# First hand-synchronised version of a pre-norm decoder layer: linear recurrence, masked cross-attention and a top-k gated feed-forward, software-pipelined over groups of four batches

A Trainium2 kernel in raw Bass, reviewed for correctness before it was run.

## The reference

~~~python
import numpy as np
import jax
import jax.numpy as jnp
def _softmax(x, axis=-1):
    return jax.nn.softmax(x, axis=axis)
def _gelu(x):
    return jax.nn.gelu(x, approximate=True)
def _silu(x):
    return jax.nn.silu(x)
def _sigmoid(x):
    return jax.nn.sigmoid(x)
def _layernorm(x, axis=-1, eps=1e-05):
    m = jnp.mean(x, axis=axis, keepdims=True)
    v = jnp.var(x, axis=axis, keepdims=True)
    return (x - m) / jnp.sqrt(v + eps)
def _scatter_add(tgt, idx, src, axis=0):
    return tgt.at[idx].add(src)
def _segment_sum(src, seg, n):
    return jax.ops.segment_sum(src, seg, n)
kernel_name = 'mk_decoder_preln_d1_seqx_r8_5a7c8f'
def setup_inputs(seed: int=0):
    np.random.seed(seed)
    _w = jnp.asarray
    def _rec_inputs():
        import jax
        import jax.numpy as jnp
        _rk = jax.random.key(seed)
        x = -0.0003929 + 0.9999 * jax.random.normal(jax.random.fold_in(_rk, 1), (64, 128, 128), jnp.float32)
        _lenS = 128 - jax.random.randint(jax.random.fold_in(_rk, 7), (64,), 0, max(1, 128 // 4) + 1, jnp.int32)
        _lenS2 = 120 - jax.random.randint(jax.random.fold_in(_rk, 8), (64,), 0, max(1, 120 // 4) + 1, jnp.int32)
        _ctx_1024P = jax.random.normal(jax.random.fold_in(_rk, 11), (64, 16, 128), jnp.float32)
        _ctx_1024c = jax.random.dirichlet(jax.random.fold_in(_rk, 511), 0.3 * jnp.ones((16,), jnp.float32), (64, 120))
        _ctx_1024t = jnp.einsum('bsk,bkd->bsd', _ctx_1024c, _ctx_1024P)
        _ctx_1024t = _ctx_1024t * jax.lax.rsqrt(jnp.mean(jnp.square(_ctx_1024t)) + 1e-12) * 0.953939
        ctx_1024 = -1.39393e-06 + 0.999914 * (_ctx_1024t + 0.3 * jax.random.normal(jax.random.fold_in(_rk, 611), (64, 120, 128), jnp.float32))
        _validS = jnp.arange(128)[None, :] < _lenS[:, None]
        _validS2 = jnp.arange(120)[None, :] < _lenS2[:, None]
        _causal = jnp.tril(jnp.ones((128, 128), dtype=bool))
        mask_BxS2_ik0 = jnp.where(jnp.broadcast_to(_validS2[:, :], (64, 120)), 0, 1).astype(jnp.int32)
        return (x, ctx_1024, mask_BxS2_ik0)
    x, ctx_1024, mask_BxS2_ik0 = _rec_inputs()
    def _L0_attn_setup():
        import jax, jax.numpy as jnp
        import numpy as np
        DIM = 128
        B, T = (4, 1024)
        key = jax.random.key(seed)
        ks = jax.random.split(key, 5)
        scale = 1.0 / np.sqrt(DIM)
        x = jax.random.normal(ks[0], (B, T, DIM), dtype=jnp.float32)
        w_in = jax.random.uniform(ks[1], (DIM, DIM), jnp.float32, -scale, scale)
        b_in = jax.random.uniform(ks[2], (DIM,), jnp.float32, -scale, scale)
        a = jnp.zeros((DIM,), jnp.float32)
        b = jnp.ones((DIM,), jnp.float32)
        w_out = jax.random.uniform(ks[3], (DIM, DIM), jnp.float32, -scale, scale)
        b_out = jax.random.uniform(ks[4], (DIM,), jnp.float32, -scale, scale)
        return {'x': x, 'w_in': w_in, 'b_in': b_in, 'a': a, 'b': b, 'w_out': w_out, 'b_out': b_out}
    _L0_attn_all = _L0_attn_setup()
    _L0_attn_in = {k: v for k, v in _L0_attn_all.items() if k in ('w_in', 'b_in', 'a', 'b', 'w_out', 'b_out')}
    del _L0_attn_all
    def _L0_xattn_setup():
        import jax, jax.numpy as jnp
        import numpy as np
        B, P, Q, H = (8, 256, 64, 128)
        key = jax.random.key(seed)
        k1, k2, k3, k4, k5 = jax.random.split(key, 5)
        passage = jax.random.normal(k1, (B, P, H), dtype=jnp.float32)
        question = jax.random.normal(k2, (B, Q, H), dtype=jnp.float32)
        q_mask = jax.random.randint(k3, (B, Q), 0, 2, dtype=jnp.int32)
        bound = 1.0 / np.sqrt(H)
        map_W = jax.random.uniform(k4, (H, H), jnp.float32, -bound, bound)
        map_b = jax.random.uniform(k5, (H,), jnp.float32, -bound, bound)
        return {'passage': passage, 'question': question, 'q_mask': q_mask, 'map_W': map_W, 'map_b': map_b}
    _L0_xattn_all = _L0_xattn_setup()
    _L0_xattn_in = {k: v for k, v in _L0_xattn_all.items() if k in ('map_W', 'map_b')}
    del _L0_xattn_all
    def _L0_ffn_setup():
        import jax, jax.numpy as jnp
        import numpy as np
        CAPACITY_RATIO = 0.75
        key = jax.random.key(seed)
        k1, k2, k3 = jax.random.split(key, 3)
        B, L, D = (4, 1024, 128)
        x = jax.random.normal(k1, (B, L, D), dtype=jnp.float32)
        w_router = jax.random.normal(k2, (D,), dtype=jnp.float32) * 0.02
        w_block = jax.random.normal(k3, (D, D), dtype=jnp.float32) * 0.02
        return {'x': x, 'w_router': w_router, 'w_block': w_block}
    _L0_ffn_all = _L0_ffn_setup()
    _L0_ffn_in = {k: v for k, v in _L0_ffn_all.items() if k in ('w_router', 'w_block')}
    del _L0_ffn_all
    return {'x': x, 'ctx_1024': ctx_1024, 'mask_BxS2_ik0': mask_BxS2_ik0, 'L0_attn_w_in': _L0_attn_in['w_in'], 'L0_attn_b_in': _L0_attn_in['b_in'], 'L0_attn_a': _L0_attn_in['a'], 'L0_attn_b': _L0_attn_in['b'], 'L0_attn_w_out': _L0_attn_in['w_out'], 'L0_attn_b_out': _L0_attn_in['b_out'], 'L0_xattn_map_W': _L0_xattn_in['map_W'], 'L0_xattn_map_b': _L0_xattn_in['map_b'], 'L0_ffn_w_router': _L0_ffn_in['w_router'], 'L0_ffn_w_block': _L0_ffn_in['w_block']}
def reference(x, ctx_1024, mask_BxS2_ik0, L0_attn_w_in, L0_attn_b_in, L0_attn_a, L0_attn_b, L0_attn_w_out, L0_attn_b_out, L0_xattn_map_W, L0_xattn_map_b, L0_ffn_w_router, L0_ffn_w_block):
    import jax
    import jax.numpy as jnp
    def _L0_attn_ref(x, w_in, b_in, a, b, w_out, b_out):
        import jax, jax.numpy as jnp
        import numpy as np
        DIM = 128
        B, T = (4, 1024)
        h = jnp.einsum('btd,ed->bte', x, w_in) + b_in
        A = jax.nn.sigmoid(a)
        def step(state, h_t):
            state = A * state + b * h_t
            return (state, state)
        init = jnp.zeros_like(h[:, 0])
        _, ys = jax.lax.scan(step, init, jnp.swapaxes(h, 0, 1))
        y = jnp.swapaxes(ys, 0, 1)
        return jnp.einsum('btd,ed->bte', y, w_out) + b_out
    def _L0_xattn_ref(passage, question, q_mask, map_W, map_b):
        import jax, jax.numpy as jnp
        import numpy as np
        B, P, Q, H = (8, 256, 64, 128)
        scores = jnp.einsum('bph,bqh->bpq', passage, question)
        mask = q_mask.astype(scores.dtype)[:, None, :]
        a = jax.nn.softmax(scores * mask, axis=-1) * mask
        alpha = a / (jnp.sum(a, axis=-1, keepdims=True) + 1e-13)
        out = jnp.einsum('bpq,bqh->bph', alpha, question)
        return jax.nn.relu(jnp.einsum('bph,oh->bpo', out, map_W) + map_b)
    def _L0_ffn_ref(x, w_router, w_block):
        import jax, jax.numpy as jnp
        import numpy as np
        CAPACITY_RATIO = 0.75
        B, L, D = x.shape
        k = max(1, int(L * CAPACITY_RATIO))
        scores = jnp.einsum('bld,d->bl', x, w_router)
        _, top_idx = jax.lax.top_k(scores, k)
        selected = jnp.take_along_axis(x, top_idx[:, :, None], axis=1)
        processed = jax.nn.gelu(jnp.einsum('bkd,de->bke', selected, w_block))
        batch_idx = jnp.arange(B)[:, None]
        out = x.at[batch_idx, top_idx].set(processed)
        return out
    x = x + _L0_attn_ref(_layernorm(x, axis=-1), L0_attn_w_in, L0_attn_b_in, L0_attn_a, L0_attn_b, L0_attn_w_out, L0_attn_b_out)
    x = x + _L0_xattn_ref(_layernorm(x, axis=-1), ctx_1024, mask_BxS2_ik0, L0_xattn_map_W, L0_xattn_map_b)
    x = x + _L0_ffn_ref(_layernorm(x, axis=-1), L0_ffn_w_router, L0_ffn_w_block)
    return x
_drawn_inputs = setup_inputs
def setup_inputs(seed=0):
    import zlib
    import numpy as np
    out = dict(_drawn_inputs(seed))
    spreads = {'L0_attn_a': (0.0, 0.1), 'L0_attn_b': (1.0, 0.2)}
    factors = {}
    for name, (base, spread) in spreads.items():
        noise = np.random.default_rng([zlib.crc32(name.encode()), seed]).standard_normal(out[name].shape)
        drawn = base * np.exp(spread * noise) if base else spread * noise
        out[name] = jnp.asarray(drawn.astype(out[name].dtype))
    for name, factor in factors.items():
        out[name] = (out[name] * factor).astype(out[name].dtype)
    return out
~~~

## The kernel

A first version; none has passed the check yet.

The kernel runs the whole decoder layer in one pass over 16 groups of four batch rows, with every engine working on a different stage of a different group in each step. Layer norms use bn_stats, a Ln/Exp first guess and one Newton step. The recurrence is a single scan per group, and the attention denominator comes from an extra column of the value matrix. Two-slot buffers and counting semaphores order the engines. A final phase ranks the router scores, applies gelu, restores the dropped rows and adds the residual.

~~~python
from contextlib import ExitStack
import concourse.bass as bass
from concourse import mybir
F32 = mybir.dt.float32
BF16 = mybir.dt.bfloat16
I32 = mybir.dt.int32
ALU = mybir.AluOpType
ACT = mybir.ActivationFunctionType
AX_X = mybir.AxisListType.X
P = 128
J = 4
U = 2
EPS = 1e-5
TINY = 1e-13
LOWEST = -3.0e38
CAPACITY = 0.75
def decoder_layer(nc: bass.Bass, x, ctx, mask, w_in, b_in, a, b, w_out, b_out, map_W, map_b, w_router, w_block, out):
    B, S, D = x.shape
    Q = ctx.shape[1]
    NG = B // J
    DROP = S - max(1, int(S * CAPACITY))
    ROUNDS = DROP // 8
    assert S == P and D == P and B % (J * U) == 0 and DROP % 8 == 0
    FIRST, LAST = -1, NG + 3
    LOOP0, LOOP1 = 4, NG - 2
    assert (LOOP1 - LOOP0) % U == 0 and LOOP1 - LOOP0 > 0
    x_dram = x.rearrange("(g j) t d -> g t j d", j=J)
    ctx_dram = ctx.rearrange("(g j) q d -> g q j d", j=J)
    out_dram = out.rearrange("(g j) t d -> g t j d", j=2 * J)
    with ExitStack() as stack:
        def sb(name, shape, dt=F32):
            return stack.enter_context(nc.sbuf_tensor(name, shape, dt))
        def ps(name, shape):
            return stack.enter_context(nc.psum_tensor(name, shape, F32))
        def sem(name):
            return stack.enter_context(nc.semaphore(name))
        ident = sb("ident", [P, P])
        flip = sb("flip", [P, P])
        w_nat = sb("w_nat", [P, 4, P])
        w_inT = sb("w_inT", [P, P])
        w_outT = sb("w_outT", [P, P])
        mapWT = sb("mapWT", [P, P])
        blockT = sb("blockT", [P, P + 1])
        cols = sb("cols", [P, 2])
        decay = sb("decay", [P, 2])
        decay_row = sb("decay_row", [P, J, S])
        mapb_all = sb("mapb_all", [P, P])
        eps_col = sb("eps_col", [P, 1])
        mask_int = sb("mask_int", [B, Q], I32)
        mask_nat = sb("mask_nat", [B, Q])
        maskT = sb("maskT", [Q, B])
        mask_tiny = sb("mask_tiny", [Q, B])
        bias_row = sb("bias_row", [65, 3, P])
        bias_rest = sb("bias_rest", [65, 2, P])
        bias_hi = sb("bias_hi", [65, 2, P], BF16)
        bias_mid = sb("bias_mid", [65, 2, P], BF16)
        bias_parts = sb("bias_parts", [65, 2, P], BF16)
        bout_parts = sb("bout_parts", [65, J, P], BF16)
        ones_bf = sb("ones_bf", [65, J * S], BF16)
        x_in = sb("x_in", [P, U, J, D])
        c_in = sb("c_in", [Q, U, J, D])
        c_masked = sb("c_masked", [Q, U, J, D])
        c_maskedT = sb("c_maskedT", [P, U, J, Q])
        xn1 = sb("xn1", [P, U, J, D])
        xn1T = sb("xn1T", [P, U, J, S])
        yT = sb("yT", [P, U, J, S])
        xn2 = sb("xn2", [P, U, J, D])
        xn2T = sb("xn2T", [P, U, J, S])
        probs = sb("probs", [P, U, J, Q])
        probsT = sb("probsT", [Q, U, J, S])
        c_mapped = sb("c_mapped", [Q, U, J, D + 1])
        att = sb("att", [P, U, J, D])
        xn3 = sb("xn3", [P, U, J, D])
        xn3T = sb("xn3T", [P, U, J, S])
        bn1 = sb("bn1", [P, U, J, 6])
        bn2 = sb("bn2", [P, U, J, 6])
        bn3 = sb("bn3", [P, U, J, 6])
        mva = sb("mva", [P, U, 2 * J, 2])
        lna = sb("lna", [P, U, 2 * J])
        ya = sb("ya", [P, U, 2 * J])
        ta = sb("ta", [P, U, 2, 2 * J])
        ra = sb("ra", [P, U, 2 * J])
        na = sb("na", [P, U, 2 * J])
        mvb = sb("mvb", [P, U, J, 2])
        lnb = sb("lnb", [P, U, J])
        yb = sb("yb", [P, U, J])
        tb = sb("tb", [P, U, 2, J])
        rb = sb("rb", [P, U, J])
        nb = sb("nb", [P, U, J])
        negmax = sb("negmax", [P, U, J])
        inv = sb("inv", [P, U, J])
        xs = sb("xs", [P, NG, J, D])
        xn3_all = sb("xn3_all", [P, NG, J, D])
        gate = sb("gate", [P, NG, J, D + 1])
        score = sb("score", [P, B])
        ranked = sb("ranked", [B, S])
        top8 = sb("top8", [B, 8])
        dropped = sb("dropped", [B, S])
        droppedT = sb("droppedT", [P, B])
        tr = [ps("tr0", [P, 512]), ps("tr1", [P, 512])]
        h_ps = ps("h_ps", [P, J, S])
        o_ps = ps("o_ps", [P, J, D])
        s_ps = ps("s_ps", [P, 512])
        m_ps = ps("m_ps", [P, J, D])
        wide = ps("wide", [P, 2, 512])
        s_view = s_ps[:, 0:J * Q].rearrange("p (j q) -> p j q", j=J)
        wide_view = wide[:, :, 0:2 * (D + 1)].rearrange("p h (j n) -> p h j n", j=2)
        consts_made = sem("consts_made")
        ident_made = sem("ident_made")
        w_loaded = sem("w_loaded")
        misc_loaded = sem("misc_loaded")
        setup_dve = sem("setup_dve")
        tanh_done = sem("tanh_done")
        setup_pe = sem("setup_pe")
        setup_copied = sem("setup_copied")
        x_loaded = [sem(f"x_loaded{s}") for s in range(U)]
        c_loaded = [sem(f"c_loaded{s}") for s in range(U)]
        bn1_done = sem("bn1_done")
        bn2_done = sem("bn2_done")
        bn3_done = sem("bn3_done")
        stats_a = sem("stats_a")
        stats_b = sem("stats_b")
        ln_a = sem("ln_a")
        ln_b = sem("ln_b")
        rs_a = sem("rs_a")
        rs_b = sem("rs_b")
        newton_a = sem("newton_a")
        newton_b = sem("newton_b")
        norm_a = sem("norm_a")
        norm_b = sem("norm_b")
        xn1_ready = sem("xn1_ready")
        xn1_turned = sem("xn1_turned")
        xn1T_ready = sem("xn1T_ready")
        h_done = sem("h_done")
        y_ready = sem("y_ready")
        o_done = sem("o_done")
        x1_ready = sem("x1_ready")
        masked_ready = sem("masked_ready")
        den_ready = sem("den_ready")
        masked_turned = sem("masked_turned")
        maskedT_ready = sem("maskedT_ready")
        mapped_done = sem("mapped_done")
        mapped_ready = sem("mapped_ready")
        xn2_scaled = sem("xn2_scaled")
        xn2_ready = sem("xn2_ready")
        xn2_turned = sem("xn2_turned")
        xn2T_ready = sem("xn2T_ready")
        scores_done = sem("scores_done")
        max_ready = sem("max_ready")
        probs_ready = sem("probs_ready")
        probs_turned = sem("probs_turned")
        probsT_ready = sem("probsT_ready")
        att_done = sem("att_done")
        inv_ready = sem("inv_ready")
        att_scaled = sem("att_scaled")
        att_ready = sem("att_ready")
        x2_ready = sem("x2_ready")
        xn3_ready = sem("xn3_ready")
        xn3_turned = sem("xn3_turned")
        xn3T_ready = sem("xn3T_ready")
        xn3_kept = [sem(f"xn3_kept{s}") for s in range(U)]
        g_done = sem("g_done")
        gate_ready = sem("gate_ready")
        score_ready = sem("score_ready")
        score_turned = sem("score_turned")
        rank_step = sem("rank_step")
        dropped_turned = sem("dropped_turned")
        drop_ready = sem("drop_ready")
        gelu_ready = sem("gelu_ready")
        picked = sem("picked")
        summed = sem("summed")
        stored = sem("stored")
        class Step:
            def __init__(self, kk, i):
                self.kk, self.i = kk, i
                self.looped = not isinstance(i, int)
            def has(self, lag):
                return self.looped or 0 <= self.kk - lag < NG
            def slot(self, lag):
                return (self.kk - lag) % U
            def group(self, lag):
                return self.kk - lag + U * self.i
            def upto(self, lag, each=1):
                return each * (self.kk - lag + 1) + (each * U) * self.i
            def landed(self, lag):
                return 16 * ((self.kk - lag) // U + 1) + 16 * self.i
        def run(engine, step):
            for kk in range(FIRST, LOOP0):
                step(Step(kk, 0))
            with engine.Fori(0, (LOOP1 - LOOP0) // U) as i:
                for kk in range(LOOP0, LOOP0 + U):
                    step(Step(kk, i))
            for kk in range(LOOP1, LAST + 1):
                step(Step(kk, 0))
        def reusable(eng, s, lag, signal):
            if s.looped or s.kk - lag >= U:
                eng.wait_ge(signal, s.upto(lag + U))
        def one_ago(eng, s, lag, signal):
            if s.looped or s.kk - lag >= 1:
                eng.wait_ge(signal, s.upto(lag + 1))
        TURNS = [(2, probs_turned, probsT_ready), (1, xn2_turned, xn2T_ready), (3, xn3_turned, xn3T_ready),
                 (-1, xn1_turned, xn1T_ready), (-1, masked_turned, maskedT_ready)]
        def turn_bank(s, n):
            return tr[(len(TURNS) * s.kk + n) % 2]
        def turn_free(eng, s, n):
            at = len(TURNS) * s.kk + n - 2
            while at >= len(TURNS) * FIRST:
                kk, m = divmod(at, len(TURNS))
                lag, _, copied = TURNS[m]
                if s.looped or 0 <= kk - lag < NG:
                    eng.wait_ge(copied, Step(kk, s.i).upto(lag))
                    return
                at -= 2
        block = stack.enter_context(nc.Block())
        @block.sync
        def _(sp):
            for n, w in enumerate((w_in, w_out, map_W, w_block)):
                sp.dma_start(w_nat[:, n, :], w).then_inc(w_loaded, 16)
            sp.dma_start(cols[:, 0:1], a.rearrange("(d o) -> d o", o=1)).then_inc(misc_loaded, 16)
            sp.dma_start(cols[:, 1:2], b.rearrange("(d o) -> d o", o=1)).then_inc(misc_loaded, 16)
            sp.dma_start(blockT[:, D:D + 1], w_router.rearrange("(d o) -> d o", o=1)).then_inc(misc_loaded, 16)
            sp.dma_start(mask_int[:], mask).then_inc(misc_loaded, 16)
            sp.dma_start(mapb_all[:], map_b.rearrange("(o d) -> o d", o=1).broadcast_to([P, D])).then_inc(misc_loaded, 16)
            for part in range(3):
                for n, v in enumerate((b_in, b, b_out)):
                    sp.dma_start(bias_row[32 * part:32 * part + 1, n, :],
                                 v.rearrange("(o d) -> o d", o=1)).then_inc(misc_loaded, 16)
            def load(s, lag):
                if s.has(lag):
                    g = s.group(lag)
                    reusable(sp, s, lag, x1_ready)
                    sp.dma_start(x_in[:, s.slot(lag)], x_dram[g]).then_inc(x_loaded[s.slot(lag)], 16)
                    reusable(sp, s, lag, masked_ready)
                    sp.dma_start(c_in[:, s.slot(lag)], ctx_dram[g]).then_inc(c_loaded[s.slot(lag)], 16)
            def step(s):
                load(s, -2)
                if s.has(3):
                    g = s.group(3)
                    sp.wait_ge(xn3_ready, s.upto(3))
                    sp.dma_start(xn3_all[:, g], xn3[:, s.slot(3)]).then_inc(xn3_kept[s.slot(3)], 16)
            load(Step(FIRST, 0), -1)
            run(sp, step)
            for n in range(NG // 2):
                sp.wait_ge(summed, n + 1)
                sp.dma_start(out_dram[n], gate[:, 2 * n:2 * n + 2, :, 0:D]).then_inc(stored, 16)
            sp.wait_ge(stored, 16 * (NG // 2))
        @block.gpsimd
        def _(pool):
            nc.gpsimd.memset(ident[:], 0.0).then_inc(ident_made, 1)
            nc.gpsimd.memset(flip[:], 0.0).then_inc(ident_made, 1)
            pool.wait_ge(ident_made, 2)
            nc.gpsimd.affine_select(out=ident[:], in_=ident[:], compare_op=ALU.not_equal, fill=1.0, base=0,
                                    pattern=[[-1, P]], channel_multiplier=1).then_inc(ident_made, 1)
            nc.gpsimd.affine_select(out=flip[:], in_=flip[:], compare_op=ALU.not_equal, fill=1.0, base=1 - P,
                                    pattern=[[1, P]], channel_multiplier=1).then_inc(ident_made, 1)
            def norm2(s, lag):
                g, p = s.group(lag), s.slot(lag)
                pool.wait_ge(norm_b, s.upto(lag))
                reusable(pool, s, lag, xn2_turned)
                nc.gpsimd.tensor_tensor(xn2[:, p], xs[:, g], rb[:, p, :].unsqueeze(2).broadcast_to([P, J, D]),
                                        ALU.mult).then_inc(xn2_scaled, 1)
                pool.wait_ge(xn2_scaled, s.upto(lag))
                nc.gpsimd.tensor_tensor(xn2[:, p], xn2[:, p], nb[:, p, :].unsqueeze(2).broadcast_to([P, J, D]),
                                        ALU.add).then_inc(xn2_ready, 1)
            def mask_context(s, lag):
                g, p = s.group(lag), s.slot(lag)
                mask_cols = maskT[:].rearrange("q (g j) -> q g j", j=J)[:, g]
                tiny_cols = mask_tiny[:].rearrange("q (g j) -> q g j", j=J)[:, g]
                pool.wait_ge(c_loaded[p], s.landed(lag))
                reusable(pool, s, lag, masked_turned)
                nc.gpsimd.tensor_tensor(c_masked[:, p], c_in[:, p], mask_cols.unsqueeze(2).broadcast_to([Q, J, D]),
                                        ALU.mult).then_inc(masked_ready, 1)
                reusable(pool, s, lag, att_done)
                nc.gpsimd.tensor_copy(c_mapped[:, p, :, D], tiny_cols).then_inc(den_ready, 1)
            def norm1(s, lag):
                p = s.slot(lag)
                q = s.kk % U
                pool.wait_ge(norm_a, s.kk - FIRST + 1 + U * s.i)
                reusable(pool, s, lag, xn1_turned)
                for j in range(J):
                    last = nc.gpsimd.tensor_scalar(xn1[:, p, j], x_in[:, p, j], ra[:, q, j:j + 1], na[:, q, j:j + 1],
                                                   ALU.mult, ALU.add)
                last.then_inc(xn1_ready, 1)
            def add_map_b(s, lag):
                p = s.slot(lag)
                pool.wait_ge(att_scaled, s.upto(lag))
                nc.gpsimd.tensor_tensor(att[:, p], att[:, p], mapb_all[:].unsqueeze(1).broadcast_to([P, J, D]),
                                        ALU.add).then_inc(att_ready, 1)
            def step(s):
                if s.has(1):
                    norm2(s, 1)
                if s.has(-1):
                    mask_context(s, -1)
                    norm1(s, -1)
                if s.has(2):
                    add_map_b(s, 2)
            pool.wait_ge(misc_loaded, 16 * 14)
            pool.wait_ge(setup_copied, 6)
            run(pool, step)
            for n in range(NG // 2):
                pool.wait_ge(picked, n + 1)
                nc.gpsimd.tensor_tensor(gate[:, 2 * n:2 * n + 2, :, 0:D].rearrange("p g j d -> p (g j) d"),
                                        gate[:, 2 * n:2 * n + 2, :, 0:D].rearrange("p g j d -> p (g j) d"),
                                        xs[:, 2 * n:2 * n + 2].rearrange("p g j d -> p (g j) d"), ALU.add).then_inc(summed, 1)
        @block.scalar
        def _(act):
            act.wait_ge(misc_loaded, 16 * 14)
            nc.scalar.activation(decay[:, 0:1], cols[:, 0:1], ACT.Tanh, scale=0.5).then_inc(tanh_done, 1)
            act.wait_ge(setup_dve, 2)
            def first_guess(s, mv, ln, y, stats, ln_sem, rs_sem, count, lo, hi, p):
                act.wait_ge(stats, count)
                nc.scalar.activation(ln[:, p, lo:hi], mv[:, p, lo:hi, 1], ACT.Ln, bias=eps_col[:, 0:1]).then_inc(ln_sem, 1)
                act.wait_ge(ln_sem, count)
                nc.scalar.activation(y[:, p, lo:hi], ln[:, p, lo:hi], ACT.Exp, scale=-0.5).then_inc(rs_sem, 1)
            def copy_turned(s, n, dst):
                lag, turned, copied = TURNS[n]
                rows, used = {0: (Q, att_done), 1: (P, scores_done), 2: (P, g_done), 3: (P, h_done),
                              4: (P, scores_done)}[n]
                width = J * Q if n == 4 else J * S
                act.wait_ge(turned, s.upto(lag))
                reusable(act, s, lag, used)
                if n == 4:
                    reusable(act, s, lag, mapped_done)
                nc.scalar.activation(dst[:, s.slot(lag)].rearrange("p j t -> p (j t)"),
                                     turn_bank(s, n)[0:rows, 0:width], ACT.Copy).then_inc(copied, 1)
            def exponentials(s, lag):
                p = s.slot(lag)
                act.wait_ge(max_ready, s.upto(lag))
                reusable(act, s, lag, probs_turned)
                for j in range(J):
                    last = nc.scalar.activation(probs[:, p, j], s_view[:, j], ACT.Exp, bias=negmax[:, p, j:j + 1])
                last.then_inc(probs_ready, 1)
            def step(s):
                if s.has(2):
                    exponentials(s, 2)
                if s.has(4):
                    act.wait_ge(g_done, s.upto(4))
                    nc.scalar.activation(gate[:, s.group(4)].rearrange("p (h j) n -> p h j n", h=2), wide_view,
                                         ACT.Copy).then_inc(gate_ready, 1)
                if s.has(2):
                    copy_turned(s, 0, probsT)
                if s.has(-1) or s.has(3):
                    lo, hi = (0 if s.has(-1) else J), (2 * J if s.has(3) else J)
                    first_guess(s, mva, lna, ya, stats_a, ln_a, rs_a, s.kk - FIRST + 1 + U * s.i, lo, hi, s.kk % U)
                if s.has(1):
                    copy_turned(s, 1, xn2T)
                if s.has(0):
                    act.wait_ge(mapped_done, s.upto(0))
                    reusable(act, s, 0, att_done)
                    nc.scalar.activation(c_mapped[:, s.slot(0), :, 0:D], m_ps[0:Q], ACT.Copy).then_inc(mapped_ready, 1)
                if s.has(3):
                    p, q, g = s.slot(3), s.kk % U, s.group(3)
                    act.wait_ge(norm_a, s.kk - FIRST + 1 + U * s.i)
                    reusable(act, s, 3, xn3_turned)
                    if s.looped or s.kk - 3 >= U:
                        act.wait_ge(xn3_kept[p], s.landed(3 + U))
                    for j in range(J):
                        last = nc.scalar.activation(xn3[:, p, j], xs[:, g, j], ACT.Identity, bias=na[:, q, J + j:J + j + 1],
                                                    scale=ra[:, q, J + j:J + j + 1])
                    last.then_inc(xn3_ready, 1)
                    copy_turned(s, 2, xn3T)
                if s.has(-1):
                    copy_turned(s, 3, xn1T)
                    copy_turned(s, 4, c_maskedT)
                if s.has(0):
                    first_guess(s, mvb, lnb, yb, stats_b, ln_b, rs_b, s.upto(0), 0, J, s.slot(0))
            run(act, step)
            act.wait_ge(gate_ready, NG)
            for n in range(NG // 2):
                v = gate[:, 2 * n:2 * n + 2, :, 0:D].rearrange("p g j d -> p (g j) d")
                nc.scalar.activation(v, v, ACT.Gelu_apprx_tanh).then_inc(gelu_ready, 1)
        @block.vector
        def _(dve):
            made = [0]
            def made_then_wait(ins):
                made[0] += 1
                ins.then_inc(setup_dve, 1)
                dve.wait_ge(setup_dve, made[0])
            nc.vector.memset(ones_bf[:], 1.0)
            made_then_wait(nc.vector.memset(bias_parts[:], 0.0))
            made_then_wait(nc.vector.memset(eps_col[:], EPS))
            nc.vector.memset(bout_parts[:], 0.0)
            nc.vector.memset(bias_row[:], 0.0) if False else None
            made_then_wait(nc.vector.memset(decay_row[:], 1.0))
            dve.wait_ge(misc_loaded, 16 * 14)
            dve.wait_ge(w_loaded, 16 * 4)
            nc.vector.tensor_scalar(w_nat[:, 0], w_nat[:, 0], cols[:, 1:2], None, ALU.mult)
            made_then_wait(nc.vector.tensor_copy(mask_nat[:], mask_int[:]))
            dve.wait_ge(tanh_done, 1)
            made_then_wait(nc.vector.tensor_scalar(decay[:, 1:2], decay[:, 0:1], 0.5, 0.5, ALU.mult, ALU.add))
            made_then_wait(nc.vector.tensor_scalar(decay_row[:], decay_row[:], decay[:, 1:2], None, ALU.mult))
            nc.vector.memset(decay_row[:, :, 0], 0.0)
            for r in (0, 32, 64):
                row = slice(r, r + 1)
                made_then_wait(nc.vector.tensor_tensor(bias_row[row, 1], bias_row[row, 0], bias_row[row, 1], ALU.mult))
                v = bias_row[row, 1:3]
                made_then_wait(nc.vector.tensor_copy(bias_hi[row], v))
                if r:
                    made_then_wait(nc.vector.tensor_tensor(bias_rest[row], v, bias_hi[row], ALU.subtract))
                    made_then_wait(nc.vector.tensor_copy(bias_mid[row], bias_rest[row]))
                if r == 64:
                    made_then_wait(nc.vector.tensor_tensor(bias_rest[row], bias_rest[row], bias_mid[row], ALU.subtract))
                src = {0: bias_hi, 32: bias_mid, 64: bias_rest}[r]
                nc.vector.tensor_copy(bias_parts[row, 0], src[row, 0])
                made_then_wait(nc.vector.tensor_copy(bout_parts[row], src[row, 1].unsqueeze(1).broadcast_to([1, J, P])))
            for n, dst in enumerate((w_inT, w_outT, mapWT, blockT)):
                dve.wait_ge(setup_pe, n + 1)
                nc.vector.tensor_copy(dst[:, 0:P], tr[n % 2][:, 0:P]).then_inc(setup_copied, 1)
            dve.wait_ge(setup_pe, 5)
            nc.vector.tensor_copy(maskT[:], tr[0][0:Q, 0:B]).then_inc(setup_copied, 1)
            nc.vector.tensor_scalar(mask_tiny[:], tr[0][0:Q, 0:B], TINY, None, ALU.add).then_inc(setup_copied, 1)
            def newton(mv, y, t, r, n, p, lo, hi, chain, count, done):
                var, mean = mv[:, p, lo:hi, 1], mv[:, p, lo:hi, 0]
                y, t0, t1, r, n = y[:, p, lo:hi], t[:, p, 0, lo:hi], t[:, p, 1, lo:hi], r[:, p, lo:hi], n[:, p, lo:hi]
                nc.vector.scalar_tensor_tensor(t0, y, -0.5, y, ALU.mult, ALU.mult).then_inc(chain, 1)
                dve.wait_ge(chain, count + 1)
                nc.vector.scalar_tensor_tensor(t1, var, EPS, t0, ALU.add, ALU.mult).then_inc(chain, 1)
                dve.wait_ge(chain, count + 2)
                nc.vector.scalar_tensor_tensor(r, t1, 1.5, y, ALU.add, ALU.mult).then_inc(chain, 1)
                dve.wait_ge(chain, count + 3)
                nc.vector.scalar_tensor_tensor(n, mean, -1.0, r, ALU.mult, ALU.mult).then_inc(done, 1)
            def statistics(s, lag, src, bn, mv, col0, p, bn_sem, agg_sem):
                q = s.slot(lag)
                for j in range(J):
                    last = nc.vector.bn_stats(bn[:, q, j], src[:, j])
                last.then_inc(bn_sem, 1)
                dve.wait_ge(bn_sem, s.upto(lag))
                for j in range(J):
                    last = nc.vector.bn_aggr(mv[:, p, col0 + j], bn[:, q, j])
                if agg_sem is not None:
                    last.then_inc(agg_sem, 1)
            def step(s):
                nth = s.kk - FIRST + U * s.i
                if s.has(1):
                    dve.wait_ge(rs_b, s.upto(1))
                    newton(mvb, yb, tb, rb, nb, s.slot(1), 0, J, newton_b, s.upto(2, 3), norm_b)
                if s.has(2):
                    dve.wait_ge(scores_done, s.upto(2))
                    reusable(dve, s, 2, probs_ready)
                    nc.vector.tensor_reduce(negmax[:, s.slot(2)], s_view, AX_X, ALU.max, negate=True).then_inc(max_ready, 1)
                if s.has(3):
                    g = s.group(3)
                    dve.wait_ge(att_ready, s.upto(3))
                    nc.vector.scalar_tensor_tensor(xs[:, g].rearrange("p j d -> p (j d)"),
                                                   att[:, s.slot(3)].rearrange("p j d -> p (j d)"), 0.0,
                                                   xs[:, g].rearrange("p j d -> p (j d)"), ALU.max,
                                                   ALU.add).then_inc(x2_ready, 1)
                a_last = s.has(3)
                if s.has(-1):
                    dve.wait_ge(x_loaded[s.slot(-1)], s.landed(-1))
                    statistics(s, -1, x_in[:, s.slot(-1)], bn1, mva, 0, s.kk % U, bn1_done, None if a_last else stats_a)
                if s.has(3):
                    dve.wait_ge(x2_ready, s.upto(3))
                    statistics(s, 3, xs[:, s.group(3)], bn3, mva, J, s.kk % U, bn3_done, stats_a)
                if s.has(0):
                    dve.wait_ge(h_done, s.upto(0))
                    reusable(dve, s, 0, o_done)
                    nc.vector.tensor_tensor_scan(yT[:, s.slot(0)].rearrange("p j t -> p (j t)"),
                                                 decay_row[:].rearrange("p j t -> p (j t)"),
                                                 h_ps[:].rearrange("p j t -> p (j t)"), 0.0, ALU.mult,
                                                 ALU.add).then_inc(y_ready, 1)
                if s.has(-1) or s.has(3):
                    lo, hi = (0 if s.has(-1) else J), (2 * J if s.has(3) else J)
                    dve.wait_ge(rs_a, nth + 1)
                    newton(mva, ya, ta, ra, na, s.kk % U, lo, hi, newton_a, 3 * nth, norm_a)
                if s.has(2):
                    p = s.slot(2)
                    dve.wait_ge(att_done, s.upto(2))
                    nc.vector.reciprocal(inv[:, p].rearrange("p (h j) -> p h j", h=2),
                                         wide_view[:, :, :, D]).then_inc(inv_ready, 1)
                    dve.wait_ge(inv_ready, s.upto(2))
                    nc.vector.tensor_tensor(att[:, p].rearrange("p (h j) d -> p h j d", h=2), wide_view[:, :, :, 0:D],
                                            inv[:, p].rearrange("p (h j) -> p h j", h=2).unsqueeze(3)
                                            .broadcast_to([P, 2, 2, D]), ALU.mult).then_inc(att_scaled, 1)
                if s.has(0):
                    g = s.group(0)
                    dve.wait_ge(o_done, s.upto(0))
                    nc.vector.tensor_tensor(xs[:, g], o_ps[:], x_in[:, s.slot(0)], ALU.add).then_inc(x1_ready, 1)
                    dve.wait_ge(x1_ready, s.upto(0))
                    statistics(s, 0, xs[:, g], bn2, mvb, 0, s.slot(0), bn2_done, stats_b)
            run(dve, step)
            dve.wait_ge(gate_ready, NG)
            nc.vector.tensor_copy(score[:].rearrange("p (g j) -> p g j", j=J), gate[:, :, :, D]).then_inc(score_ready, 1)
            dve.wait_ge(score_turned, 1)
            ranks = [0]
            def ranked_then_wait(ins):
                ranks[0] += 1
                ins.then_inc(rank_step, 1)
                dve.wait_ge(rank_step, ranks[0])
            ranked_then_wait(nc.vector.tensor_scalar(ranked[:], tr[0][0:B, 0:S], -1.0, None, ALU.mult))
            for _ in range(ROUNDS):
                ranked_then_wait(nc.vector.max(top8[:], ranked[:]))
                ranked_then_wait(nc.vector.match_replace(ranked[:], top8[:], ranked[:], LOWEST))
            ranked_then_wait(nc.vector.tensor_scalar(dropped[:, ::-1], ranked[:], LOWEST, None, ALU.is_equal))
            dve.wait_ge(dropped_turned, 1)
            ranked_then_wait(nc.vector.tensor_copy(droppedT[:], tr[1][:, 0:B]))
            for n in range(NG // 2):
                dve.wait_ge(gelu_ready, n + 1)
                if n == 0:
                    for q in range(U):
                        dve.wait_ge(xn3_kept[q], 16 * (NG // U))
                b0 = 2 * J * n
                nc.vector.copy_predicated(gate[:, 2 * n:2 * n + 2, :, 0:D].rearrange("p g j d -> p (g j) d"),
                                          droppedT[:, b0:b0 + 2 * J].bitcast(mybir.dt.uint32).unsqueeze(2)
                                          .broadcast_to([P, 2 * J, D]),
                                          xn3_all[:, 2 * n:2 * n + 2].rearrange("p g j d -> p (g j) d")).then_inc(picked, 1)
        @block.tensor
        def _(pe):
            pe.wait_ge(ident_made, 4)
            pe.wait_ge(setup_dve, 4)
            pe.wait_ge(w_loaded, 16 * 4)
            for n in range(4):
                if n >= 2:
                    pe.wait_ge(setup_copied, n - 1)
                nc.tensor.transpose(tr[n % 2][:, 0:P], w_nat[:, n], ident[:]).then_inc(setup_pe, 1)
            pe.wait_ge(setup_copied, 3)
            nc.tensor.transpose(tr[0][0:Q, 0:B], mask_nat[:], ident[0:B, 0:B]).then_inc(setup_pe, 1)
            pe.wait_ge(setup_copied, 6)
            def turn(s, n, src, ready, rows, cols_):
                lag, turned, _ = TURNS[n]
                pe.wait_ge(ready, s.upto(lag))
                turn_free(pe, s, n)
                dst = turn_bank(s, n)
                for j in range(J):
                    last = nc.tensor.transpose(dst[0:cols_, j * rows:(j + 1) * rows], src[0:rows, s.slot(lag), j],
                                               ident[0:rows, 0:rows])
                last.then_inc(turned, 1)
            def input_product(s, lag):
                pe.wait_ge(xn1T_ready, s.upto(lag))
                one_ago(pe, s, lag, y_ready)
                flat = h_ps[:].rearrange("p j t -> p (j t)")
                nc.tensor.matmul(flat, w_inT[:], xn1T[:, s.slot(lag)].rearrange("p j t -> p (j t)"), start=True, stop=False)
                nc.tensor.matmul(flat, bias_parts[:, 0], ones_bf[:], start=False, stop=True).then_inc(h_done, 1)
            def output_product(s, lag):
                pe.wait_ge(y_ready, s.upto(lag))
                one_ago(pe, s, lag, x1_ready)
                flat = o_ps[:].rearrange("p j t -> p (j t)")
                nc.tensor.matmul(flat, ones_bf[:, 0:S], bout_parts[:].rearrange("p j d -> p (j d)"), start=True, stop=False)
                for j in range(J):
                    last = nc.tensor.matmul(o_ps[:, j], yT[:, s.slot(lag), j], w_outT[:], start=False, stop=(j == J - 1))
                last.then_inc(o_done, 1)
            def map_context(s, lag):
                pe.wait_ge(maskedT_ready, s.upto(lag))
                one_ago(pe, s, lag, mapped_ready)
                for j in range(J):
                    last = nc.tensor.matmul(m_ps[0:Q, j], c_maskedT[:, s.slot(lag), j], mapWT[:], start=True, stop=True)
                last.then_inc(mapped_done, 1)
            def scores(s, lag):
                pe.wait_ge(xn2T_ready, s.upto(lag))
                one_ago(pe, s, lag, probs_ready)
                for j in range(J):
                    last = nc.tensor.matmul(s_view[:, j], xn2T[:, s.slot(lag), j], c_maskedT[:, s.slot(lag), j],
                                            start=True, stop=True)
                last.then_inc(scores_done, 1)
            def attend(s, lag):
                pe.wait_ge(probsT_ready, s.upto(lag))
                pe.wait_ge(mapped_ready, s.upto(lag))
                pe.wait_ge(den_ready, s.upto(lag))
                if s.has(lag + 2):
                    pe.wait_ge(gate_ready, s.upto(lag + 2))
                else:
                    one_ago(pe, s, lag, att_scaled)
                for j in range(J):
                    last = nc.tensor.matmul(wide_view[:, j // 2, j % 2], probsT[:, s.slot(lag), j],
                                            c_mapped[:, s.slot(lag), j], start=True, stop=True)
                last.then_inc(att_done, 1)
            def feed_forward(s, lag):
                pe.wait_ge(xn3T_ready, s.upto(lag))
                if s.has(lag - 1):
                    pe.wait_ge(att_scaled, s.upto(lag - 1))
                else:
                    one_ago(pe, s, lag, gate_ready)
                for j in range(J):
                    last = nc.tensor.matmul(wide_view[:, j // 2, j % 2], xn3T[:, s.slot(lag), j], blockT[:],
                                            start=True, stop=True)
                last.then_inc(g_done, 1)
            def step(s):
                if s.has(4):
                    feed_forward(s, 4)
                if s.has(0):
                    input_product(s, 0)
                if s.has(2):
                    turn(s, 0, probs, probs_ready, P, Q)
                if s.has(0):
                    map_context(s, 0)
                if s.has(2):
                    attend(s, 2)
                if s.has(1):
                    turn(s, 1, xn2, xn2_ready, P, D)
                if s.has(0):
                    output_product(s, 0)
                if s.has(1):
                    scores(s, 1)
                if s.has(3):
                    turn(s, 2, xn3, xn3_ready, P, D)
                if s.has(-1):
                    turn(s, 3, xn1, xn1_ready, P, D)
                    turn(s, 4, c_masked, masked_ready, Q, D)
            run(pe, step)
            pe.wait_ge(score_ready, 1)
            nc.tensor.transpose(tr[0][0:B, 0:S], score[:], flip[:]).then_inc(score_turned, 1)
            pe.wait_ge(rank_step, 2 * ROUNDS + 2)
            nc.tensor.transpose(tr[1][:, 0:B], dropped[:], ident[0:B, 0:B]).then_inc(dropped_turned, 1)
INPUTS = ["x", "ctx_1024", "mask_BxS2_ik0", "L0_attn_w_in", "L0_attn_b_in", "L0_attn_a", "L0_attn_b", "L0_attn_w_out",
          "L0_attn_b_out", "L0_xattn_map_W", "L0_xattn_map_b", "L0_ffn_w_router", "L0_ffn_w_block"]
def kernel(**inputs):
    import numpy as np
    import concourse.bacc as bacc
    from concourse.bass_utils import run_bass_kernel_spmd
    nc = bacc.Bacc("TRN2", target_bir_lowering=False, num_devices=1)
    arrays, args = {}, []
    for name in INPUTS:
        array = np.ascontiguousarray(inputs[name])
        arrays[f"in_{name}"] = array
        args.append(nc.dram_tensor(f"in_{name}", array.shape, mybir.dt.from_np(array.dtype), kind="ExternalInput").ap())
    out = nc.dram_tensor("out", inputs["x"].shape, F32, kind="ExternalOutput").ap()
    decoder_layer(nc, *args, out)
    result = run_bass_kernel_spmd(nc, [arrays], core_ids=[0])
    return result.results[0]["out"]
~~~

## The check

The check is the build for the chip, then a run in the instruction-level simulator with its race detector on. The run must end, and the outputs must be finite and agree with the reference within bounds. The ways it can end:

A. it passes
B. a data race: two accesses to the same memory (SBUF, PSUM or DRAM) that nothing orders, a PSUM bank conflict among them
C. a semaphore race: a wait that different increments can meet, or an increment or clear that is not ordered with a wait and can change what the wait sees
D. deadlock or hang: instructions wait on each other for ever, whether the build finds the cycle, the simulator stops, or the run times out
E. NaN or inf turns up in an output or on the way
F. wrong values: finite, but they differ from the reference by more than the check allows
G. a read of memory that was never written or still holds another tile's data, or an access out of bounds
H. the build refuses the kernel: no space, an operand or instruction that the hardware rules do not allow, or a check of the builder such as low-precision accumulation
I. the chip stops the program with an error

## The review, before the run

**Resources.** PSUM is `tr0`, `tr1`, `h_ps`, `o_ps`, `s_ps` and `m_ps` at one bank each plus `wide` at two, which makes eight. SBUF comes to roughly 174 KiB per partition, under the roughly 208 KiB usable. About 68 semaphores are used.

**Setup.** `misc_loaded` gets 5 + 9 = 14 DMAs, which matches `16 * 14`. The weight transposes alternate `tr[0]` and `tr[1]`, each reuse guarded by `setup_copied`. The bias rows at partitions 0, 32 and 64 are written before use, and the other rows of `bias_parts` and `bout_parts` are zeroed.

**DMA semaphores.** `x_loaded`, `c_loaded` and `xn3_kept` are per slot, and each reload waits for the last consumer, so one transfer per semaphore is in flight.

**Transpose banks.** `turn_free` looks back two turns of equal parity. `len(TURNS) * U` = 10 is even, so banks agree across loop trips.

**Other PSUM banks.** `wide` alternates between `attend` and `feed_forward` through `gate_ready` and `att_scaled`. `s_ps` waits for `probs_ready`, `m_ps` for `mapped_ready`, `h_ps` for `y_ready` and `o_ps` for `x1_ready`. All are ordered.

**Pool.** The two dependent `xn2` operations have a wait on `xn2_scaled` between them.

**Newton counts.** `3 * nth` and `s.upto(2, 3)` both match three increments per call.

**Least trusted place: `c_mapped` in `mask_context`.** Its last column is written by Pool at lag -1, so group g is written in step g-1. `attend(s, 2)` reads it in step g+2. That lifetime spans four steps, but `c_mapped` has U = 2 slots. The guard is `reusable(pool, s, lag, att_done)`. With lag = -1 it becomes `att_done >= s.upto(1)`, which is kk.

Step kk = 1 in numbers:
- Pool finishes `norm2` for group 0 and the `c_masked` product for group 2. Since kk - lag = 2 >= U, it then waits for `att_done >= 1`.
- The first `att_done` increment comes from `attend` for group 0. `if s.has(2)` first holds on PE at kk = 2.
- PE at kk = 1 must first pass `turn(s, 3, xn1, xn1_ready, P, D)`, which waits for `xn1_ready >= s.upto(-1)` = 3.
- `norm1` raises `xn1_ready` to 1 at kk = -1 and to 2 at kk = 0. The third increment belongs to Pool's `norm1` at kk = 1, which follows the blocked `mask_context` in program order.

Pool therefore waits for PE step 2, while PE step 1 waits for Pool. No other instruction increments either semaphore. This is an unsatisfiable set of semaphore waits, the first kernel-level cause named in the Trainium skill's page on debugging hangs. ACT, DVE and SP then stop behind the pair.

The ACT write of `c_mapped[..., 0:D]` uses the same `att_done` guard but at lag 0. It needs the `attend` of group kk-2, which PE runs in the same step before depending on that copy, so it is safe. Only the denominator column is placed too early for two slots.

**Numerics, if it ran to the end.** The denominator trick matches the reference: Σe·mask + 1e-13·Σe. `w_in`, `w_out` and `map_W` need transposing. The reference contracts `w_block` as `'bkd,de->bke'`, so the moving operand should be `w_block` itself. The setup loop transposes it into `blockT` anyway, so the gelu branch would be wrong. The run cannot reach that output.

**Build risks.** The store pairs `out_dram[n]`, shaped [128, 8, 128], with a [128, 2, 4, 128] view of `gate`. `dropped[:, ::-1]` uses a negative step. Either could be refused while the kernel is being built, before the hang. No uncovered race was found in steps -1 to 1.

Chances: A 1%, B 4%, C 2%, D 77%, E 1%, F 3%, G 2%, H 9%, I 1%.

Forecast: D

## The result

The version deadlocked.

~~~text
DeadlockException: Deadlock detected!
simulate(): machine quiescent with 18 timeline(s) still parked — deadlock:
  core 0 I-1000: parked on DeviceAcquire { device: Engine { engine: DVE, component: WAIT_STAGE }, role: OTHER, parts: DeviceParts { mask: 65535, mode: 0 } }
  core 0 I-1001: parked on DeviceAcquire { device: Engine { engine: DVE, component: WAIT_STAGE }, role: OTHER, parts: DeviceParts { mask: 65535, mode: 0 } }
  core 0 I-1002: parked on DeviceAcquire { device: Engine { engine: DVE, component: WAIT_STAGE }, role: OTHER, parts: DeviceParts { mask: 65535, mode: 0 } }
  core 0 I-1003: parked on DeviceAcquire { device: Engine { engine: DVE, component: WAIT_STAGE }, role: OTHER, parts: DeviceParts { mask: 65535, mode: 0 } }
  core 0 I-1005: parked on DeviceAcquire { device: Engine { engine: DVE, component: WAIT_STAGE }, role: OTHER, parts: DeviceParts { mask: 65535, mode: 0 } }
  core 0 I-1006: parked on DeviceAcquire { device: Engine { engine: DVE, component: WAIT_STAGE }, role: OTHER, parts: DeviceParts { mask: 65535, mode: 0 } }
  core 0 I-1007: parked on DeviceAcquire { device: Engine { engine: DVE, component: WAIT_STAGE }, role: OTHER, parts: DeviceParts { mask: 65535, mode: 0 } }
  core 0 I-1008: parked on DeviceAcquire { device: Engine { engine: DVE, component: ISSUE_QUEUE }, role: OTHER, parts: DeviceParts { mask: 65535, mode: 0 } }
  core 0 I-1685: parked on SemWait { wait: SyncWait { sync_type: semaphore, id: 125, ant_name: Some("xn1_ready"), wait_mode: sem_ge_imm, wait_value: Some(3), wait_reg: None }, receive_overhead_ns: 12 }
  core 0 I-217: parked on SemWait { wait: SyncWait { sync_type: semaphore, id: 147, ant_name: Some("att_done"), wait_mode: sem_ge_imm, wait_value: Some(1), wait_reg: None }, receive_overhead_ns: 35 }
  core 0 I-219: parked on DeviceAcquire { device: Engine { engine: Pool, component: WAIT_STAGE }, role: OTHER, parts: DeviceParts { mask: 65535, mode: 0 } }
  core 0 I-436: parked on SemWait { wait: SyncWait { sync_type: semaphore, id: 126, ant_name: Some("xn1_turned"), wait_mode: sem_ge_imm, wait_value: Some(3), wait_reg: None }, receive_overhead_ns: 4 }
  core 0 I-83: parked on SemWait { wait: SyncWait { sync_type: semaphore, id: 131, ant_name: Some("x1_ready"), wait_mode: sem_ge_imm, wait_value: Some(3), wait_reg: None }, receive_overhead_ns: 0 }
  core 0 I-990: parked on SemWait { wait: SyncWait { sync_type: semaphore, id: 120, ant_name: Some("rs_b"), wait_mode: sem_ge_imm, wait_value: Some(2), wait_reg: None }, receive_overhead_ns: 7 }
[cut]
~~~

## The repair

A later version passed the same check. Against the failing version:

~~~diff
--- before.py
+++ after.py
@@ -36,11 +36,11 @@
             return stack.enter_context(nc.semaphore(name))
         ident = sb("ident", [P, P])
         flip = sb("flip", [P, P])
-        w_nat = sb("w_nat", [P, 4, P])
+        w_nat = sb("w_nat", [P, 3, P])
         w_inT = sb("w_inT", [P, P])
         w_outT = sb("w_outT", [P, P])
         mapWT = sb("mapWT", [P, P])
-        blockT = sb("blockT", [P, P + 1])
+        block_in = sb("block_in", [P, P + 1])
         cols = sb("cols", [P, 2])
         decay = sb("decay", [P, 2])
         decay_row = sb("decay_row", [P, J, S])
@@ -105,7 +105,6 @@
         wide = ps("wide", [P, 2, 512])
         s_view = s_ps[:, 0:J * Q].rearrange("p (j q) -> p j q", j=J)
         wide_view = wide[:, :, 0:2 * (D + 1)].rearrange("p h (j n) -> p h j n", j=2)
-        consts_made = sem("consts_made")
         ident_made = sem("ident_made")
         w_loaded = sem("w_loaded")
         misc_loaded = sem("misc_loaded")
@@ -195,6 +194,9 @@
         def reusable(eng, s, lag, signal):
             if s.looped or s.kk - lag >= U:
                 eng.wait_ge(signal, s.upto(lag + U))
+        def apart(eng, s):
+            if s.looped:
+                eng.nop(nofuse=True)
         def one_ago(eng, s, lag, signal):
             if s.looped or s.kk - lag >= 1:
                 eng.wait_ge(signal, s.upto(lag + 1))
@@ -214,11 +216,12 @@
         block = stack.enter_context(nc.Block())
         @block.sync
         def _(sp):
-            for n, w in enumerate((w_in, w_out, map_W, w_block)):
+            for n, w in enumerate((w_in, w_out, map_W)):
                 sp.dma_start(w_nat[:, n, :], w).then_inc(w_loaded, 16)
+            sp.dma_start(block_in[:, 0:D], w_block).then_inc(w_loaded, 16)
             sp.dma_start(cols[:, 0:1], a.rearrange("(d o) -> d o", o=1)).then_inc(misc_loaded, 16)
             sp.dma_start(cols[:, 1:2], b.rearrange("(d o) -> d o", o=1)).then_inc(misc_loaded, 16)
-            sp.dma_start(blockT[:, D:D + 1], w_router.rearrange("(d o) -> d o", o=1)).then_inc(misc_loaded, 16)
+            sp.dma_start(block_in[:, D:D + 1], w_router.rearrange("(d o) -> d o", o=1)).then_inc(misc_loaded, 16)
             sp.dma_start(mask_int[:], mask).then_inc(misc_loaded, 16)
             sp.dma_start(mapb_all[:], map_b.rearrange("(o d) -> o d", o=1).broadcast_to([P, D])).then_inc(misc_loaded, 16)
             for part in range(3):
@@ -265,18 +268,20 @@
             def mask_context(s, lag):
                 g, p = s.group(lag), s.slot(lag)
                 mask_cols = maskT[:].rearrange("q (g j) -> q g j", j=J)[:, g]
-                tiny_cols = mask_tiny[:].rearrange("q (g j) -> q g j", j=J)[:, g]
                 pool.wait_ge(c_loaded[p], s.landed(lag))
                 reusable(pool, s, lag, masked_turned)
                 nc.gpsimd.tensor_tensor(c_masked[:, p], c_in[:, p], mask_cols.unsqueeze(2).broadcast_to([Q, J, D]),
                                         ALU.mult).then_inc(masked_ready, 1)
+            def sum_column(s, lag):
+                tiny_cols = mask_tiny[:].rearrange("q (g j) -> q g j", j=J)[:, s.group(lag)]
                 reusable(pool, s, lag, att_done)
-                nc.gpsimd.tensor_copy(c_mapped[:, p, :, D], tiny_cols).then_inc(den_ready, 1)
+                nc.gpsimd.tensor_copy(c_mapped[:, s.slot(lag), :, D], tiny_cols).then_inc(den_ready, 1)
             def norm1(s, lag):
                 p = s.slot(lag)
                 q = s.kk % U
                 pool.wait_ge(norm_a, s.kk - FIRST + 1 + U * s.i)
                 reusable(pool, s, lag, xn1_turned)
+                apart(pool, s)
                 for j in range(J):
                     last = nc.gpsimd.tensor_scalar(xn1[:, p, j], x_in[:, p, j], ra[:, q, j:j + 1], na[:, q, j:j + 1],
                                                    ALU.mult, ALU.add)
@@ -294,8 +299,10 @@
                     norm1(s, -1)
                 if s.has(2):
                     add_map_b(s, 2)
+                if s.has(0):
+                    sum_column(s, 0)
             pool.wait_ge(misc_loaded, 16 * 14)
-            pool.wait_ge(setup_copied, 6)
+            pool.wait_ge(setup_copied, 5)
             run(pool, step)
             for n in range(NG // 2):
                 pool.wait_ge(picked, n + 1)
@@ -307,6 +314,7 @@
             act.wait_ge(misc_loaded, 16 * 14)
             nc.scalar.activation(decay[:, 0:1], cols[:, 0:1], ACT.Tanh, scale=0.5).then_inc(tanh_done, 1)
             act.wait_ge(setup_dve, 2)
+            nc.scalar.preload_act_table_set("natural_log_exp_and_others")
             def first_guess(s, mv, ln, y, stats, ln_sem, rs_sem, count, lo, hi, p):
                 act.wait_ge(stats, count)
                 nc.scalar.activation(ln[:, p, lo:hi], mv[:, p, lo:hi, 1], ACT.Ln, bias=eps_col[:, 0:1]).then_inc(ln_sem, 1)
@@ -380,7 +388,6 @@
             made_then_wait(nc.vector.memset(bias_parts[:], 0.0))
             made_then_wait(nc.vector.memset(eps_col[:], EPS))
             nc.vector.memset(bout_parts[:], 0.0)
-            nc.vector.memset(bias_row[:], 0.0) if False else None
             made_then_wait(nc.vector.memset(decay_row[:], 1.0))
             dve.wait_ge(misc_loaded, 16 * 14)
             dve.wait_ge(w_loaded, 16 * 4)
@@ -403,12 +410,12 @@
                 src = {0: bias_hi, 32: bias_mid, 64: bias_rest}[r]
                 nc.vector.tensor_copy(bias_parts[row, 0], src[row, 0])
                 made_then_wait(nc.vector.tensor_copy(bout_parts[row], src[row, 1].unsqueeze(1).broadcast_to([1, J, P])))
-            for n, dst in enumerate((w_inT, w_outT, mapWT, blockT)):
+            for n, dst in enumerate((w_inT, w_outT, mapWT)):
                 dve.wait_ge(setup_pe, n + 1)
                 nc.vector.tensor_copy(dst[:, 0:P], tr[n % 2][:, 0:P]).then_inc(setup_copied, 1)
-            dve.wait_ge(setup_pe, 5)
-            nc.vector.tensor_copy(maskT[:], tr[0][0:Q, 0:B]).then_inc(setup_copied, 1)
-            nc.vector.tensor_scalar(mask_tiny[:], tr[0][0:Q, 0:B], TINY, None, ALU.add).then_inc(setup_copied, 1)
+            dve.wait_ge(setup_pe, 4)
+            nc.vector.tensor_copy(maskT[:], tr[1][0:Q, 0:B]).then_inc(setup_copied, 1)
+            nc.vector.tensor_scalar(mask_tiny[:], tr[1][0:Q, 0:B], TINY, None, ALU.add).then_inc(setup_copied, 1)
             def newton(mv, y, t, r, n, p, lo, hi, chain, count, done):
                 var, mean = mv[:, p, lo:hi, 1], mv[:, p, lo:hi, 0]
                 y, t0, t1, r, n = y[:, p, lo:hi], t[:, p, 0, lo:hi], t[:, p, 1, lo:hi], r[:, p, lo:hi], n[:, p, lo:hi]
@@ -421,10 +428,12 @@
                 nc.vector.scalar_tensor_tensor(n, mean, -1.0, r, ALU.mult, ALU.mult).then_inc(done, 1)
             def statistics(s, lag, src, bn, mv, col0, p, bn_sem, agg_sem):
                 q = s.slot(lag)
+                apart(dve, s)
                 for j in range(J):
                     last = nc.vector.bn_stats(bn[:, q, j], src[:, j])
                 last.then_inc(bn_sem, 1)
                 dve.wait_ge(bn_sem, s.upto(lag))
+                apart(dve, s)
                 for j in range(J):
                     last = nc.vector.bn_aggr(mv[:, p, col0 + j], bn[:, q, j])
                 if agg_sem is not None:
@@ -509,13 +518,13 @@
             pe.wait_ge(ident_made, 4)
             pe.wait_ge(setup_dve, 4)
             pe.wait_ge(w_loaded, 16 * 4)
-            for n in range(4):
+            for n in range(3):
                 if n >= 2:
                     pe.wait_ge(setup_copied, n - 1)
                 nc.tensor.transpose(tr[n % 2][:, 0:P], w_nat[:, n], ident[:]).then_inc(setup_pe, 1)
-            pe.wait_ge(setup_copied, 3)
-            nc.tensor.transpose(tr[0][0:Q, 0:B], mask_nat[:], ident[0:B, 0:B]).then_inc(setup_pe, 1)
-            pe.wait_ge(setup_copied, 6)
+            pe.wait_ge(setup_copied, 2)
+            nc.tensor.transpose(tr[1][0:Q, 0:B], mask_nat[:], ident[0:B, 0:B]).then_inc(setup_pe, 1)
+            pe.wait_ge(setup_copied, 5)
             def turn(s, n, src, ready, rows, cols_):
                 lag, turned, _ = TURNS[n]
                 pe.wait_ge(ready, s.upto(lag))
@@ -571,7 +580,7 @@
                 else:
                     one_ago(pe, s, lag, gate_ready)
                 for j in range(J):
-                    last = nc.tensor.matmul(wide_view[:, j // 2, j % 2], xn3T[:, s.slot(lag), j], blockT[:],
+                    last = nc.tensor.matmul(wide_view[:, j // 2, j % 2], xn3T[:, s.slot(lag), j], block_in[:],
                                             start=True, stop=True)
                 last.then_inc(g_done, 1)
             def step(s):
~~~

## Which parts matter

Each of these was run through the same check:

- the repair without its part at lines 297 to 383 (from `pool.wait_ge(misc_loaded, 16 * 14)`) of the failing version: deadlocked, as before

## Why

**The lines.** In `mask_context`, called as `mask_context(s, -1)`, Pool runs `reusable(pool, s, lag, att_done)` and then `nc.gpsimd.tensor_copy(c_mapped[:, p, :, D], tiny_cols)`. With lag -1 the guard is `att_done >= s.upto(1)`, which is kk in the unrolled steps. It asks that `attend` of group kk-1 be finished, and PE runs that in its step kk+1. The column for group g is written in step g-1 and read in step g+2, while `c_mapped` has only U = 2 slots.

**Waiter and holder at kk = 1.** Pool's order is `norm2`, then `mask_context(s, -1)`, then `norm1(s, -1)`. `norm2` and the `c_masked` product complete. Since kk - lag = 2, the guard is active and waits for `att_done >= 1`. Behind it stands `norm1`, which would give the third `xn1_ready` increment; the first two came at kk = -1 and kk = 0.

On PE, `turn(s, 3, xn1, xn1_ready, P, D)` stands near the end of step 1 and waits for `xn1_ready >= 3`. The first `attend` stands behind it, in step 2. Pool waits for an `attend` that PE holds back, and PE waits for a `norm1` that Pool holds back.

**The message.** It shows `att_done` at 1 and `xn1_ready` at 3. The parked lines name no engine for semaphore waits, but code order fixes them:
- `xn1_turned` at 3 is ACT's `copy_turned(s, 3, xn1T)` at kk = 1.
- `rs_b` at 2 is DVE at kk = 2. ACT's increment comes from the second `first_guess` of step 1, after that `copy_turned`.
- `x1_ready` at 3 is SP's `load(s, -2)` at kk = 2.
- DVE and ACT also wait for `att_done >= 1` at kk = 2, but DVE does so later than `rs_b`, and ACT is still parked in step 1. The parked `att_done` wait is therefore Pool's, which agrees with I-219 queued at Pool's wait stage.

**What removes it.** The repair takes the copy out of `mask_context`, puts it in `sum_column`, and calls `sum_column(s, 0)` at the end of Pool's step. The guard becomes `att_done >= s.upto(2)`, which is the `attend` of group kk-2. PE reaches that in step kk without needing this step's column. By then `add_map_b(s, 2)` has already waited for `att_scaled` of the same group, so the guard adds no new wait. The column is now written two steps before its read, which two slots can hold. This is a cure: the reuse guard remains and its order is now attainable.

**What has no part in this deadlock.** `w_nat`, `blockT` and `block_in` correct a separate fault. The reference uses `w_block` untransposed, and the failing version would have multiplied by its transpose, an output it never reached. The `setup_copied` and `setup_pe` counts follow from one transpose fewer. The table preload, the `apart` nops and the removal of `consts_made` and of the dead memset line touch neither wait of the cycle.

**The run of parts.** By line position, the part left out holds the call of `sum_column`, the change of `setup_copied` from 6 to 5, the preload and the dead line. Without it, Pool waits for `setup_copied` at 6 while DVE now gives 3 + 2 = 5. `den_ready` would also never rise. Either would hang by itself, so this run confirms that the part is needed but does not single out the column's placement. Its message is not printed.

**Not settled.** The move alone was not run; from the code it should end the deadlock and leave the `w_block` fault. Nothing shown says whether the nops or the preload are needed for the check.

## On a chip

It would hang there too: neither semaphore has another incrementer, and Pool and PE each reach their wait before the increment the other needs. This rests on the code and on the Trainium skill's page on debugging hangs, which lists an unsatisfiable set of semaphore waits as a cause of hangs; it was not run on a chip.

## The review in hindsight

The review was right in letter and in cause. The deciding step was turning the guard into a number and asking where its increment stands in PE's order: "With lag = -1 it becomes `att_done >= s.upto(1)`, which is kk." It then placed both sides at kk = 1: "`if s.has(2)` first holds on PE at kk = 2", against a `turn` in step 1 that needs `norm1`. The two values it derived, `att_done` at 1 and `xn1_ready` at 3, are those in the tool's message.

It also separated the faulty guard at lag -1 from the safe ACT guard at lag 0, which is the lag the repair adopts. It found the transposed `w_block` and said that the run would not reach it.

Its build worries came to nothing. The failing version built and ran, and the passing version keeps both the `out_dram[n]` store and `dropped[:, ::-1]` unchanged.

## What to carry to other kernels

In a software pipeline, count for each buffer the steps from its write to its last read and compare them with its slots. A reuse guard that asks for a read in a later step than its own can close a cycle even when every count matches. Turn each guard into a step number on the engine that satisfies it, then check what that engine must pass first. When a run without one part of a repair still hangs, check whether the remaining counts could hang on their own before crediting that part.
